# A change to a kernel

A Trainium2 kernel in raw Bass. Each change is traced through the code before it is run; then its result is given, and at the end why.

## The inputs

From the reference program:

~~~python
kernel_name = 'mk_decoder_postln_d2_seqx_r4_9e2a17'
~~~

The reference program's inputs, by name, type and shape:

~~~text
x: float32 [16, 128, 256]
ctx_512: float32 [16, 128, 128]
itok_BxS2xS_0_7: int32 [16, 128, 128]
L0_attn_w_attn: float32 [256, 768]
L0_attn_b_attn: float32 [768]
L0_attn_w_proj: float32 [256, 256]
L0_attn_b_proj: float32 [256]
L0_xattn_proj_in: float32 [8, 512, 256]
L0_xattn_proj_out: float32 [8, 256, 512]
L0_ffn_q_w: float32 [256, 256]
L0_ffn_k_w: float32 [256, 256]
L0_ffn_v_w: float32 [256, 256]
L0_ffn_out_w: float32 [256, 256]
L0_ffn_gate_w: float32 [256, 256]
L0_ffn_gate_b: float32 [256]
L0_ffn_scale_w: float32 [16, 16]
L0_ffn_n1_g: float32 [256]
L0_ffn_n1_b: float32 [256]
L0_ffn_n2_g: float32 [256]
L0_ffn_n2_b: float32 [256]
L0_ffn_moe_gate_w: float32 [256, 8]
L0_ffn_moe_gate_b: float32 [8]
L0_ffn_w1: float32 [8, 256, 512]
L0_ffn_b1: float32 [8, 512]
L0_ffn_ln_g: float32 [8, 512]
L0_ffn_ln_b: float32 [8, 512]
L0_ffn_w2: float32 [8, 512, 256]
L0_ffn_b2: float32 [8, 256]
L0_ffn_res_scale: float32 [8]
L1_attn_w_qkv: float32 [768, 256]
L1_attn_w_out: float32 [256, 256]
L1_attn_b_out: float32 [256]
L1_xattn_Wq: float32 [256, 256]
L1_xattn_bq: float32 [256]
L1_xattn_Wk: float32 [128, 256]
L1_xattn_bk: float32 [256]
L1_xattn_Wv: float32 [128, 256]
L1_xattn_bv: float32 [256]
L1_xattn_Wo: float32 [256, 256]
L1_xattn_bo: float32 [256]
L1_ffn_router_w: float32 [256, 8]
L1_ffn_w_gate: float32 [8, 256, 128]
L1_ffn_w_up: float32 [8, 256, 128]
L1_ffn_w_down: float32 [8, 128, 256]
L1_ffn_ws_gate: float32 [256, 256]
L1_ffn_ws_up: float32 [256, 256]
L1_ffn_ws_down: float32 [256, 256]
~~~

## The kernel

This version passes the check below. Parts that the changes do not touch are left out, as marked.

~~~python
from contextlib import ExitStack
import concourse.bass as bass
import concourse.mybir as mybir
# ... lines 4 to 9 stand in the diff
ACT = mybir.ActivationFunctionType
AX = mybir.AxisListType
P = 128
NB = 16
D = 256
KT = D // P
# ... lines 16 to 20 left out
E = 8
HID = 512
HC = HID // P
F1 = 128
GB = 4
NGR = NB // GB
TOK = NB * P
SLOTS = (TOK + E * (P - 1)) // P
UNITS = E + D // F1
ROW = 2 * D + 4
EPS = 1e-5
BIG = 1e30
CAUSAL, SCALED, ROTARY, CROSS = range(4)
# ... lines 34 to 39 left out
def wait(eng, sem, value):
    if isinstance(value, int) and value <= 0:
        return
    eng.wait_ge(sem, value)
# ... lines 44 to 52 left out
def program(nc, t, out):
    ctx = ExitStack()
    with ctx:
        def sb(name, shape, dt=F32):
            return ctx.enter_context(nc.sbuf_tensor(name, shape, dt))
        def sem(name):
            return ctx.enter_context(nc.semaphore(name))
        def dram(name, shape, dt=F32):
            return nc.dram_tensor(name, shape, dt).ap()
        x1 = dram("x1_dram", [NB, P, D])
        x2 = dram("x2_dram", [NB, P, D])
        xr = dram("xr_dram", [NB, P, D])
        x3_rows = dram("x3_dram", [TOK, D])
# ... lines 66 to 69 left out
        X_IN = [t["x"], x2, x3, x4]
        X_OUT = [x1, xr, x4, x5]
        bank = [ctx.enter_context(nc.psum_tensor(f"bank{i}", [P, 512], F32)) for i in range(8)]
        QKB, VB, OTB, TB = bank[0], bank[1], bank[2], bank[3]
        SB = [bank[4], bank[5]]
        PTB = [bank[6], bank[7]]
# ... lines 76 to 83 stand in the diff
        v = [sb(f"v_{i}", [P, H, HP]) for i in range(2)]
        wqkv = sb("wqkv", [P, 4, KT, 3 * D])
        wo = sb("wo", [P, 4, KT, D])
        gatew = sb("gatew", [P, KT, D])
        bqkv = sb("bqkv", [P, 2, 3 * D])
        bout = sb("bout", [P, 4, D])
        scalew = sb("scalew", [P, D])
# ... lines 91 to 101 stand in the diff
        n2g = sb("n2g", [P, D])
        n2b = sb("n2b", [P, D])
        ones = sb("ones", [P, P])
# ... lines 105 to 113 left out
        x_stored = [sem(f"x_stored_{i}") for i in range(2)]
# ... lines 115 to 141 left out
        passed = sem("passed")
# ... lines 143 to 148 left out
        gated_done = sem("gated_done")
        gatedT_made = sem("gatedT_made")
# ... lines 151 to 171 stand in the diff
        r_logit_made = sem("r_logit_made")
        r_logit_kept = sem("r_logit_kept")
# ... lines 174 to 191 left out
        t_y = sem("t_y")
# ... lines 193 to 213 left out
        f_ln = sem("f_ln")
        f_done = sem("f_done")
# ... lines 216 to 224 stand in the diff
                (n2g[:], t["n2_g"]), (n2b[:], t["n2_b"]), (blog[:], t["b_log"]), (descend[:], t["descend"]), (ascend[:], t["ascend"]),
                (iotas[:].rearrange("p e b -> p (e b)"), t["iotas"]), (slotn[:].rearrange("p s e -> p (s e)"), t["slotn"]),
                (keepmask[:].rearrange("p e b -> p (e b)"), t["keepmask"])]
        LOADED = 16 * (len(consts) + len(rows))
        with nc.Block() as block:
            @block.sync
            def _(sp):
# ... lines 232 to 237 left out
            def _(dve):
                dve.wait_ge(loaded, LOADED)
                dve.tensor_copy(identb[:], ident[:])
                dve.tensor_copy(maskq[:], maskf[:].unsqueeze(1).broadcast_to([P, HG, P]))
            @block.gpsimd
            def _(pool):
                pool.memset(minus_half[:], -0.5).then_inc(init, 1)
# ... lines 245 to 247 left out
                    pool.memset(v[i][:], 0.0).then_inc(init, 1)
                pool.wait_ge(init, 5)
# ... lines 250 to 261 stand in the diff
                return scope.enter_context(nc.sbuf_tensor(f"{name}_{stage}", shape, dt))
            x = [sb(f"x_{i}", [P, D]) for i in range(2)]
# ... lines 264 to 288 left out
            gated = sb("gated", [P, D])
            TL, TR = TB[:, 0:D], TB[:, D:2 * D]
            def attention_sp(sp, stage):
                src, dst = X_IN[stage], X_OUT[stage]
                def load(a):
                    wait(sp, xT_made, a.n - 1)
                    wait(sp, xb_done, a.n - 1)
                    sp.dma_start(x[a.p][:], src[bass.ds(a.b, 1)].rearrange("a p n -> (a p) n")).then_inc(x_loaded[a.p], 16)
                    if stage == CROSS:
                        sp.dma_start(cx[a.p][:], t["ctx"][bass.ds(a.b, 1)].rearrange("a p n -> (a p) n")).then_inc(x_loaded[a.p], 16)
                def store(a):
                    sp.wait_ge(ln_done, a.n + 1)
                    sp.dma_start(dst[bass.ds(a.b, 1)].rearrange("a p n -> (a p) n"), xo[a.p][:]).then_inc(x_stored[a.p], 16)
# ... lines 302 to 459 left out
            def attention_dve(dve, stage):
# ... lines 461 to 568 left out
                def normalise(l):
# ... lines 570 to 572 left out
                    if stage == SCALED:
                        dve.tensor_scalar(tmpb[:, 0:D], y[:], mv[:, 0:1], rstd[:], ALU.subtract, ALU.mult).then_inc(n1_step, 1)
                        dve.wait_ge(n1_step, 2 * l.b + 1)
                        dve.tensor_tensor(tmpb[:, D:2 * D], tmpb[:, 0:D], n1g[:], ALU.mult).then_inc(n1_step, 1)
                        dve.wait_ge(n1_step, 2 * l.b + 2)
                        dve.tensor_tensor(xo[l.p][:], tmpb[:, D:2 * D], n1b[:], ALU.add).then_inc(ln_done, 1)
                    else:
                        dve.tensor_scalar(xo[l.p][:], y[:], mv[:, 0:1], rstd[:], ALU.subtract, ALU.mult).then_inc(ln_done, 1)
# ... lines 581 to 583 left out
            def attention_pool(pool, stage):
                def step(a, c, l):
                    if a:
                        pool.wait_ge(x_loaded[a.p], x_count(a, stage))
                        wait(pool, res_done, a.n - 1)
                        pool.tensor_tensor(xb[a.p][:], x[a.p][:], bout[:, stage, :], ALU.add).then_inc(xb_done, 1)
                    if l:
                        pool.wait_ge(ln_step, 3 * l.n + 3)
                        wait(pool, ln_done, l.n)
                        pool.tensor_tensor(rstd[:], var[:], minus_half[:, 0:1], ALU.pow).then_inc(rstd_done, 1)
                attention_steps(pool, stage, step)
            with nc.Block() as block:
                @block.sync
                def _(sp):
                    attention_sp(sp, stage)
                @block.tensor
                def _(pe):
                    attention_pe(pe, stage)
                @block.scalar
                def _(act):
                    for dst, src in prefetch:
                        act.dma_start(dst[:], src).then_inc(big_loaded, 16)
                    attention_act(act, stage)
                @block.vector
                def _(dve):
                    attention_dve(dve, stage)
                @block.gpsimd
                def _(pool):
# ... lines 612 to 757 stand in the diff
            def sb(name, shape, dt=F32):
                return scope.enter_context(nc.sbuf_tensor(name, shape, dt))
# ... lines 760 to 763 left out
            with nc.Block() as block:
                @block.sync
                def _(sp):
                    def load(g, i):
                        sp.dma_start(xin[i][:], xr[bass.ds(g * GB, GB)].rearrange("b p n -> p b n")).then_inc(r_loaded[i], 16)
                    load(0, 0)
                    load(1, 1)
# ... lines 771 to 775 left out
                def _(pool):
                    pool.memset(fill[:], 0.0).then_inc(r_meta, 1)
                    pool.wait_ge(r_meta, 1)
                    pool.memset(fill[:].bitcast(I32)[:, 2 * D + 1:2 * D + 2], TOK).then_inc(r_meta, 1)
# ... lines 780 to 784 left out
                    pool.iota(meta[:].bitcast(I32)[:, :, 1], pattern=[[P, NB]], base=0, channel_multiplier=1).then_inc(r_meta, 1)
                    pool.wait_ge(filled, 16)
                @block.tensor
                def _(pe):
# ... lines 789 to 804 left out
                def _(act):
# ... lines 806 to 812 left out
                def _(dve):
# ... lines 814 to 826 left out
            flat = lambda a: a[:].rearrange("p a b -> p (a b)")
            over = lambda a: a[:].unsqueeze(2).broadcast_to([P, NB, E])
            down = descend[:].unsqueeze(1).broadcast_to([P, NB, E])
            with nc.Block() as block:
                @block.vector
                def _(dve):
# ... lines 833 to 876 left out
                def _(act):
# ... lines 878 to 880 left out
                def _(pe):
                    pe.wait_ge(r_step, R_ONEHOT)
                    pe.matmul(bank[0][:, 0:E * NB], lower[:], flat(onehot), start=True, stop=True).then_inc(r_rank, 1)
                    pe.matmul(bank[1][:, 0:E * NB], ones[:], flat(onehot), start=True, stop=True).then_inc(r_rank, 1)
            rowt = [sb(f"rowt_{i}", [P, ROW]) for i in range(2)]
            idx = [sb(f"idx_{i}", [P, 1], U32) for i in range(2)]
            with nc.Block() as block:
                @block.sync
                def _(sp):
                    def load(b, i):
                        sp.dma_start(rowt[i][:, 0:D], xr[bass.ds(b, 1)].rearrange("a p n -> (a p) n")).then_inc(row_loaded[i], 16)
                        sp.dma_start(rowt[i][:, D:2 * D], x2[bass.ds(b, 1)].rearrange("a p n -> (a p) n")).then_inc(row_loaded[i], 16)
# ... lines 893 to 899 left out
                def _(dve):
                    def put(b, i):
                        dve.tensor_copy(rowt[i][:, 2 * D:ROW].unsqueeze(1), meta[:, bass.ds(b, 1), :]).then_inc(row_meta, 1)
                        dve.tensor_copy(idx[i][:], posu[:, bass.ds(b, 1)]).then_inc(row_meta, 1)
                    put(0, 0)
                    put(1, 1)
                    with dve.Fori(0, NB // 2 - 1) as j:
                        for u in range(2):
                            dve.wait_ge(row_sent[u], j * 16 + 16)
                            dve.sem_inc(passed, 1)
                            put(j * 2 + (2 + u), u)
                @block.gpsimd
                def _(pool):
                    with pool.Fori(0, NB // 2) as j:
                        for u in range(2):
                            pool.wait_ge(row_loaded[u], j * 32 + 32)
                            pool.wait_ge(row_meta, j * 4 + (2 * u + 2))
                            pool.sem_inc(passed, 1)
                            pool.indirect_dma_start(out=routed[:, :], out_offset=bass.IndirectOffsetOnAxis(ap=idx[u][:, 0:1], axis=0),
                                                    in_=rowt[u][:], in_offset=None).then_inc(row_sent[u], 16)
# ... lines 920 to 926 stand in the diff
            rowt = [sb(f"t_row_{i}", [P, ROW]) for i in range(4)]
            b1t = [sb(f"t_b1_{i}", [P, HID]) for i in range(4)]
            b2t = [sb(f"t_b2_{i}", [P, D]) for i in range(4)]
            part = [sb(f"t_par_{i}", [P, 2 * HC + 1]) for i in range(4)]
            xTt = sb("t_xT", [P, KT, P])
            hb = sb("t_hb", [P, HID])
            hn = [sb(f"t_hn_{i}", [P, HID]) for i in range(2)]
            hT = sb("t_hT", [P, HC, P])
# ... lines 935 to 953 left out
            with nc.Block() as block:
                @block.sync
                def _(sp):
                    def load(n, i, turn):
                        e = sp.value_load(se[0:1, bass.ds(n, 1)], min_val=0, max_val=E - 1)
                        wait(sp, t_end, n * 6 - 21)
                        sp.dma_start(rowt[i][:], routed[bass.ds(n * P, P), :]).then_inc(t_loaded[i], 16)
                        sp.dma_start(b1t[i][:], t["b1"][bass.ds(e, 1)].rearrange("a n -> (a n)").partition_broadcast(P)).then_inc(t_loaded[i], 16)
                        sp.dma_start(b2t[i][:], t["b2"][bass.ds(e, 1)].rearrange("a n -> (a n)").partition_broadcast(P)).then_inc(t_loaded[i], 16)
                        sp.dma_start(part[i][:], t["par"][bass.ds(e, 1)].rearrange("a p n -> (a p) n")).then_inc(t_loaded[i], 16)
# ... lines 964 to 971 left out
                def _(pool):
                    def step(x, a, c, d):
                        if a:
# ... lines 975 to 977 left out
                            pool.tensor_tensor(rs1[:], var1[:], minus_half[:, 0:1], ALU.pow).then_inc(t_rs1, 1)
                        if d:
# ... lines 980 to 982 left out
                            pool.tensor_tensor(rs3[:], var3[:], minus_half[:, 0:1], ALU.pow).then_inc(t_rs3, 1)
                        if c:
                            n, i, turn = c
                            pool.wait_ge(t_y, n * 7 + (Y_C + 7))
                            pool.tensor_tensor(rs2[:], var2[:], minus_half[:, 0:1], ALU.pow).then_inc(t_rs2, 1)
                        if d:
                            n, i, turn = d
                            pool.wait_ge(t_z, n + 1)
                            pool.sem_inc(passed, 1)
                            pool.indirect_dma_start(out=x3_rows[:, :], out_offset=bass.IndirectOffsetOnAxis(
                                ap=token[i][:, 0:1], axis=0), in_=z[i % 2][:], in_offset=None,
                                bounds_check=TOK - 1, oob_is_err=False).then_inc(t_sent[i], 16)
                        if c:
# ... lines 996 to 998 left out
                            pool.tensor_tensor(xpb[:], rowt[i][:, D:2 * D], n2b[:], ALU.add).then_inc(t_xb, 1)
                    steps(pool, step)
                    for i in range(4):
# ... lines 1002 to 1008 stand in the diff
                            e = pe.value_load(se[0:1, bass.ds(n, 1)], min_val=0, max_val=E - 1)
                            pe.wait_ge(t_xT_kept, n + 1)
                            wait(pe, t_h, n * 4 - 7)
                            for k in range(KT):
                                ins = pe.matmul(HB[i % 2][:], xTt[:, k, :], wa[:, k, bass.ds(e, 1), :].rearrange("p a n -> p (a n)"),
                                                start=k == 0, stop=k == KT - 1)
                            ins.then_inc(t_h_made, 1)
                        if c:
                            n, i, turn = c
                            pe.wait_ge(t_hn, n + 1)
                            wait(pe, t_gelu, n * HC - HC)
                            for k in range(HC):
# ... lines 1021 to 1029 left out
                        if c:
                            n, i, turn = c
                            e = pe.value_load(se[0:1, bass.ds(n, 1)], min_val=0, max_val=E - 1)
                            pe.wait_ge(t_gelu, n * HC + HC)
                            wait(pe, t_y, n * 7 + (Y_C - 12))
# ... lines 1035 to 1040 left out
                def _(act):
# ... lines 1042 to 1056 left out
                def _(dve):
# ... lines 1058 to 1068 left out
                    def step(x, a, c, d):
                        if a:
                            n, i, turn = a
                            first = chain(t_h, n * 4)
# ... lines 1073 to 1093 left out
                        if c:
                            n, i, turn = c
                            x1r, wsum = rowt[i][:, 0:D], rowt[i][:, 2 * D:2 * D + 1]
                            dve.tensor_copy(token[i][:], rowt[i][:].bitcast(U32)[:, 2 * D + 1:2 * D + 2]).then_inc(t_y, 1)
# ... lines 1098 to 1108 left out
                        if a:
# ... lines 1110 to 1112 left out
                            dve.tensor_scalar(hn[m % 2][:], hb[:], mvt[:, 0:1], rs1[:], ALU.subtract, ALU.mult).then_inc(t_hn, 1)
                        if c:
                            middle(lambda: dve.bn_stats(st2[:], res[:]))
                        if d:
# ... lines 1117 to 1119 left out
                            dve.tensor_scalar(z[m % 2][:], w3[:], mv3[:, 0:1], rs3[:], ALU.subtract, ALU.mult).then_inc(t_z, 1)
                        if c:
                            middle(lambda: aggregate(mv2, st2))
                            middle(lambda: dve.tensor_scalar(var2[:], mv2[:, 1:2], EPS, None, ALU.add))
# ... lines 1124 to 1130 stand in the diff
            xg = sb("xg", [P, GB, D])
            xres = sb("xres", [P, GB, D])
            xgT = sb("xgT", [P, KT, GB * P])
# ... lines 1134 to 1136 left out
            hid = [sb(f"hid_{i}", [P, GB * P]) for i in range(2)]
            yg = sb("yg", [P, GB, D])
            xog = sb("xog", [P, GB, D])
            stg = sb("stg", [P, GB, 6])
            mvg = sb("mvg", [P, GB, 2])
            varg = sb("varg", [P, GB])
            rstdg = sb("rstdg", [P, GB])
# ... lines 1144 to 1146 left out
            flat = lambda a: a[:].rearrange("p a b -> p (a b)")
# ... lines 1148 to 1151 left out
            with nc.Block() as block:
                @block.sync
                def _(sp):
                    def group(ap, g):
                        return ap[bass.ds(g * GB, GB)].rearrange("b p n -> p b n")
                    def load(g):
                        sp.wait_ge(f_xres, g + 1)
                        sp.wait_ge(f_xT_made, g * KT + KT)
                        sp.dma_start(xg[:], group(x5, g)).then_inc(f_loaded, 16)
                    def store(g):
                        sp.wait_ge(f_done, g * GB + 2 * GB)
                        sp.dma_start(group(out, g), xog[:]).then_inc(f_stored, 16)
                    load(0)
                    with sp.Fori(0, NGR - 1) as g:
                        load(g + 1)
                        store(g)
                    store(NGR - 1)
                    sp.wait_ge(f_stored, 16 * (NGR + 1))
                @block.gpsimd
                def _(pool):
                    with pool.Fori(0, NGR) as g:
                        pool.wait_ge(f_loaded, g * 16 + 16)
                        pool.wait_ge(f_res, g * GB + GB)
                        pool.sem_inc(passed, 1)
# ... lines 1176 to 1184 stand in the diff
                            for i in range(KT):
                                ins = pe.matmul(GBANK[:], w7g[:, i, k, :], xgT[:, i, :], start=i == 0, stop=i == KT - 1)
                            ins.then_inc(f_gate_made, 1)
                            pe.wait_ge(f_hid, g * UNITS + (k + 3))
                            for i in range(KT):
                                ins = pe.matmul(UBANK[:], w7u[:, i, k, :], xgT[:, i, :], start=i == 0, stop=i == KT - 1)
# ... lines 1191 to 1199 left out
                        def out_product(k):
                            if k == 0:
                                pe.wait_ge(f_res, g * GB + GB)
                            pe.wait_ge(f_hid, g * UNITS + (k + 4))
# ... lines 1204 to 1226 left out
                def _(act):
# ... lines 1228 to 1242 left out
                def _(dve):
                    with dve.Fori(0, NGR) as g:
# ... lines 1245 to 1270 left out
                        dve.tensor_scalar(keep[:], drop[:], -1.0, 1.0, ALU.mult, ALU.add).then_inc(f_keep, 1)
# ... lines 1272 to 1274 left out
                        for k in range(UNITS):
                            dve.wait_ge(f_silu, g * UNITS + (k + 2))
                            dve.wait_ge(f_up_made, g * UNITS + (k + 1))
                            dve.wait_ge(f_o_made, g * UNITS + (k + 1))
                            if k < SHARED:
                                dve.tensor_tensor(hid[k % 2][:], UBANK[:], silu[k % 2][:], ALU.mult).then_inc(f_hid, 1)
                            else:
                                dve.tensor_tensor(prod[k % 2][:], UBANK[:], silu[k % 2][:], ALU.mult).then_inc(f_prod, 1)
                                dve.wait_ge(f_prod, g * E + (k - SHARED + 1))
                                dve.wait_ge(f_wB_kept, g * E + (k - SHARED + 2))
                                dve.tensor_tensor(hid[k % 2][:], prod[k % 2][:], wB[k % 2][:], ALU.mult).then_inc(f_hid, 1)
                        dve.wait_ge(f_o_made, g * UNITS + (UNITS + 2))
                        dve.wait_ge(f_xres, g + 2)
                        for b in range(GB):
                            dve.tensor_tensor(yg[:, b, :], bank[b][:, 0:D], xres[:, b, :], ALU.add).then_inc(f_res, 1)
                        for b in range(GB):
                            dve.wait_ge(f_res, g * GB + (b + 1 + GB))
                            dve.bn_stats(stg[:, b, :], yg[:, b, :]).then_inc(f_ln, 1)
                        dve.wait_ge(f_ln, g * 6 + 4)
                        dve.sem_inc(passed, 1)
                        for b in range(GB):
                            ins = dve.bn_aggr(mvg[:, b, :], stg[:, b, :])
                        ins.then_inc(f_ln, 1)
                        dve.wait_ge(f_ln, g * 6 + 5)
                        dve.tensor_scalar(varg[:], mvg[:, :, 1], EPS, None, ALU.add).then_inc(f_ln, 1)
                        dve.wait_ge(f_rstd, g + 1)
                        dve.wait_ge(f_stored, g * 16 + 16)
                        for b in range(GB):
# ... lines 1303 to 1320 stand in the diff
        return w.reshape(w.shape[0] // P, P, w.shape[1]).transpose(1, 0, 2)
    wqkv = np.zeros((P, 4, KT, 3 * D), np.float32)
    wqkv[:, 0] = kt(g["L0_attn_w_attn"])
    for i, n in enumerate(("q", "k", "v")):
# ... lines 1325 to 1331 left out
    masked = np.where(key > query, -BIG, 0.0).astype(np.float32)
    inv_freq = (1.0 / 10000.0 ** (np.arange(0, DK, 2, dtype=np.float32) / DK)).astype(np.float32)
    freqs = np.arange(P, dtype=np.float32)[:, None] * inv_freq[None, :]
    def expert_in(w):
# ... lines 1336 to 1347 stand in the diff
        "w7d": np.concatenate([g["L1_ffn_ws_down"].reshape(D // F1, F1, D), g["L1_ffn_w_down"]]).transpose(1, 0, 2),
        "w7r": kt(g["L1_ffn_router_w"]), "wlog": kt(g["L0_ffn_moe_gate_w"]), "b_log": g["L0_ffn_moe_gate_b"],
        "n2_g": g["L0_ffn_n2_g"], "n2_b": g["L0_ffn_n2_b"],
        "ones": np.ones((P, P), np.float32), "lower": np.triu(np.ones((P, P), np.float32), 1),
# ... lines 1352 to 1355 left out
        "x": g["x"], "ctx": g["ctx_512"], "itok": g["itok_BxS2xS_0_7"],
# ... lines 1357 to 1376 left out
~~~

## The check

Each version is built for the chip and then run in the instruction-level simulator with its race detector on. The run must end, and the outputs must be finite and agree with the reference within bounds. A version can fail by a data race, a semaphore race, a deadlock, NaN or inf, wrong values, a read of memory that it has not written, or a refusal by the build. The simulator fills memory that was never written with NaN and refuses most reads of bytes that still belong to an earlier tile.

## Change 1, to the kernel above

~~~diff
--- before.py
+++ after.py
@@ -4,6 +4,7 @@
 import numpy as np
 F32 = mybir.dt.float32
 BF16 = mybir.dt.bfloat16
+F32R = mybir.dt.float32r
 I32 = mybir.dt.int32
 U32 = mybir.dt.uint32
 ALU = mybir.AluOpType
@@ -76,8 +77,7 @@
         ident = sb("ident", [P, P])
         identb = sb("identb", [P, P], BF16)
         maskq = sb("maskq", [P, HG, P], BF16)
-        maskf = sb("maskf", [P, P])
-        minus_half = sb("minus_half", [P, 4])
+        minus_half = sb("minus_half", [P, NB])
         cosb = sb("cosb", [P, DK // 2])
         sinb = sb("sinb", [P, 2, DK // 2])
         qk = sb("qk", [P, 2, H, HP])
@@ -91,11 +91,6 @@
         gateb = sb("gateb", [P, D])
         n1g = sb("n1g", [P, D])
         n1b = sb("n1b", [P, D])
-        wa = sb("wa", [P, KT, E, HID])
-        wb = sb("wb", [P, E, HC, D])
-        w7g = sb("w7g", [P, KT, UNITS, F1])
-        w7u = sb("w7u", [P, KT, UNITS, F1])
-        w7d = sb("w7d", [P, UNITS, D])
         w7r = sb("w7r", [P, KT, E])
         wlog = sb("wlog", [P, KT, E])
         blog = sb("blog", [P, E])
@@ -151,21 +146,29 @@
         gatedT_kept = sem("gatedT_kept")
         n1_step = sem("n1_step")
         big_loaded = sem("big_loaded")
-        e_loaded = sem("e_loaded")
+        e_loaded = [sem(f"e_loaded_{g}") for g in range(NGR)]
+        e_ctx = sem("e_ctx")
+        e_wloaded = sem("e_wloaded")
         e_stored = sem("e_stored")
         e_xT_made = sem("e_xT_made")
         e_gate_made = sem("e_gate_made")
         e_z_made = sem("e_z_made")
         e_o_made = sem("e_o_made")
-        e_xT_kept = sem("e_xT_kept")
+        e_xTh = sem("e_xTh")
         e_gate_kept = sem("e_gate_kept")
+        e_hi = sem("e_hi")
+        e_xTl = sem("e_xTl")
+        e_itokf = sem("e_itokf")
+        e_number = sem("e_number")
         e_masked = sem("e_masked")
-        e_hid = sem("e_hid")
-        e_res = sem("e_res")
+        e_tmp = sem("e_tmp")
+        e_lo = sem("e_lo")
+        e_acc = sem("e_acc")
         e_ln = sem("e_ln")
-        e_xres = sem("e_xres")
+        e_done = sem("e_done")
+        e_whi = sem("e_whi")
+        e_wlo = sem("e_wlo")
         e_rstd = sem("e_rstd")
-        e_done = sem("e_done")
         r_loaded = [sem(f"r_loaded_{i}") for i in range(2)]
         r_xT_made = sem("r_xT_made")
         r_xT_kept = sem("r_xT_kept")
@@ -216,9 +219,10 @@
         f_xres = sem("f_xres")
         f_rstd = sem("f_rstd")
         rope_step = sem("rope_step")
+        start = ExitStack()
+        maskf = start.enter_context(nc.sbuf_tensor("maskf", [P, P], F32))
         consts = [(ident, t["ident"]), (maskf, t["maskq"]), (cosb, t["cos"]), (sinb, t["sin"]), (wqkv, t["wqkv"]), (wo, t["wo"]), (gatew, t["gatew"]),
                   (wlog, t["wlog"]), (w7r, t["w7r"]), (ones, t["ones"]), (lower, t["lower"])]
-        big = [(wa, t["wa0"]), (wb, t["wb0"]), (w7g, t["w7g"]), (w7u, t["w7u"]), (w7d, t["w7d"])]
         rows = [(bqkv[:, 0, :], t["b_qkv0"]), (bqkv[:, 1, :], t["b_qkv3"]), (bout[:, 0, :], t["b_o0"]),
                 (bout[:, 2, :], t["b_o2"]), (bout[:, 3, :], t["b_o3"]), (scalew[:], t["scale_w"]),
                 (gateb[:], t["gate_b"]), (n1g[:], t["n1_g"]), (n1b[:], t["n1_b"]),
@@ -250,12 +254,13 @@
                 for i in range(2):
                     pool.memset(v[i][:, :, DK:DK + 1], 1.0).then_inc(init, 1)
                 pool.wait_ge(init, 7)
-                for s_, credit in ((x_stored[0], 16), (x_stored[1], 16), (t_y, 14), (e_xres, 1), (e_xT_made, KT), (e_masked, E), (e_res, GB), (e_done, GB), (e_stored, 16),
-                                   (e_gate_kept, 1), (e_xT_kept, 1), (e_hid, 5), (e_o_made, 2), (e_gate_made, 2),
+                for s_, credit in ((x_stored[0], 16), (x_stored[1], 16), (t_y, 14), (e_o_made, 2), (e_gate_made, 2), (e_gate_kept, 1),
+                                   (e_tmp, 2), (e_lo, 2), (e_acc, 8), (e_wlo, 2),
                                    (r_xT_kept, 1), (r_logit_kept, 1), (r_logit_made, 2),
                                    (f_xres, 1), (f_xT_made, KT), (f_res, GB), (f_done, GB), (f_stored, 16), (f_xT_kept, 1), (f_wB_kept, 1),
                                    (f_silu, 1), (f_hid, 3), (f_o_made, 2), (f_logit_made, 1), (f_wB_made, 1), (f_exp, 1)):
                     pool.sem_inc(s_, credit)
+        start.close()
         def attention(stage, prefetch):
             scope = ExitStack()
             def sb(name, shape, dt=F32):
@@ -612,146 +617,208 @@
                     attention_pool(pool, stage)
             scope.close()
         R_ONEHOT, R_DIFF = 12, 13
-        Y_C = 14
-        MASK_C, GATE_C, HID_C, O_C = 2, 1, 5, 2
+        Y_C, O_C, GATE_C, KEPT_C, TMP_C, LO_C, ACC_C, WLO_C = 14, 2, 2, 1, 2, 2, 8, 2
+        STEP = 2 * NGR
         def experts0():
             scope = ExitStack()
             def sb(name, shape, dt=F32):
                 return scope.enter_context(nc.sbuf_tensor(name, shape, dt))
-            xg = sb("xg", [P, GB, D])
-            xres = sb("xres", [P, GB, D])
-            xgT = sb("xgT", [P, KT, GB * P])
-            ctxg = sb("ctxg", [P, GB, P])
-            itokg = sb("itokg", [P, GB, P], I32)
+            acc = sb("acc", [P, NB, D])
+            xTh, xTl = (sb(f"xT_{n}", [P, KT, TOK], F32R) for n in ("high", "low"))
+            ctxs = sb("ctxs", [P, TOK])
+            itok = sb("itok", [P, TOK], I32)
+            itokf = itok[:].bitcast(F32)
+            number = [sb(f"number_{i}", [P, 1]) for i in range(2)]
+            w_raw = sb("w_raw", [P, KT * HID])
+            wah, wal = ([sb(f"wa_{n}_{i}", [P, KT, HID], F32R) for i in range(2)] for n in ("high", "low"))
+            wbh, wbl = ([sb(f"wb_{n}_{i}", [P, HC, D], F32R) for i in range(2)] for n in ("high", "low"))
             masked = [sb(f"masked_{i}", [P, GB * P]) for i in range(2)]
             gateB = [sb(f"gateB_{i}", [P, GB * P]) for i in range(2)]
-            hid = [sb(f"hid_{i}", [P, HC, GB * P]) for i in range(2)]
-            yg = sb("yg", [P, GB, D])
-            xog = sb("xog", [P, GB, D])
-            stg = sb("stg", [P, GB, 6])
-            mvg = sb("mvg", [P, GB, 2])
-            varg = sb("varg", [P, GB])
-            rstdg = sb("rstdg", [P, GB])
-            def group(ap, g):
-                return ap[bass.ds(g * GB, GB)].rearrange("b p n -> p b n")
+            hidden = [sb(f"hidden_{i}", [P, GB * P]) for i in range(2)]
+            hidh, hidl = ([sb(f"hid_{n}_{i}", [P, HC, GB * P], F32R) for i in range(2)] for n in ("high", "low"))
+            stg = sb("stg", [P, NB, 6])
+            mvg = sb("mvg", [P, NB, 2])
+            varg = sb("varg", [P, NB])
+            rstdg = sb("rstdg", [P, NB])
+            def cols(g):
+                return slice(g * GB * P, (g + 1) * GB * P)
+            def flat(a):
+                return a.rearrange("p a b -> p (a b)")
             with nc.Block() as block:
                 @block.sync
                 def _(sp):
-                    def load(g):
-                        sp.wait_ge(e_xres, g + 1)
-                        sp.wait_ge(e_xT_made, g * KT + KT)
-                        sp.dma_start(xg[:], group(x1, g)).then_inc(e_loaded, 16)
-                        sp.wait_ge(e_masked, g * E + E)
-                        sp.dma_start(ctxg[:], group(t["ctx"], g)).then_inc(e_loaded, 16)
-                        sp.dma_start(itokg[:], group(t["itok"], g)).then_inc(e_loaded, 16)
-                    def store(g):
-                        sp.wait_ge(e_done, g * GB + 2 * GB)
-                        sp.dma_start(group(x2, g), xog[:]).then_inc(e_stored, 16)
+                    for g in range(NGR):
+                        sp.dma_start(acc[:, g * GB:(g + 1) * GB, :], x1[g * GB:(g + 1) * GB].rearrange("b p n -> p b n")).then_inc(e_loaded[g], 16)
+                    def load(e):
+                        for i, w in enumerate(("wa0", "wb0")):
+                            sp.wait_ge(e_wlo, e * 2 + (i + WLO_C))
+                            sp.dma_start(w_raw[:], t[w][bass.ds(e, 1)].rearrange("a p n -> (a p) n")).then_inc(e_wloaded, 16)
                     load(0)
-                    with sp.Fori(0, NGR - 1) as g:
-                        load(g + 1)
-                        store(g)
-                    store(NGR - 1)
-                    sp.wait_ge(e_stored, 16 * (NGR + 1))
+                    sp.dma_start(ctxs[:].rearrange("p (b n) -> p b n", b=NB), t["ctx"].rearrange("b p n -> p b n")).then_inc(e_ctx, 16)
+                    sp.dma_start(itok[:].rearrange("p (b n) -> p b n", b=NB), t["itok"].rearrange("b p n -> p b n")).then_inc(e_ctx, 16)
+                    with sp.Fori(0, E - 1) as e:
+                        load(e + 1)
+                    for g in range(NGR):
+                        sp.wait_ge(e_done, (g + 1) * GB)
+                        sp.dma_start(x2[g * GB:(g + 1) * GB].rearrange("b p n -> p b n"), acc[:, g * GB:(g + 1) * GB, :]).then_inc(e_stored, 16)
+                    sp.wait_ge(e_stored, 16 * NGR)
                 @block.gpsimd
                 def _(pool):
-                    with pool.Fori(0, NGR) as g:
-                        pool.wait_ge(e_loaded, g * 48 + 48)
-                        pool.wait_ge(e_res, g * GB + GB)
-                        pool.sem_inc(passed, 1)
-                        pool.tensor_copy(xres[:], xg[:]).then_inc(e_xres, 1)
-                        pool.wait_ge(e_ln, g * 6 + 6)
-                        pool.wait_ge(e_done, g * GB + GB)
-                        pool.tensor_tensor(rstdg[:], varg[:], minus_half[:], ALU.pow).then_inc(e_rstd, 1)
+                    def split(e, i, last):
+                        pool.wait_ge(e_o_made, last)
+                        for k, (high, low) in enumerate(((wah, wal), (wbh, wbl))):
+                            pool.wait_ge(e_wloaded, e * 32 + (16 * k + 16))
+                            pool.sem_inc(passed, 1)
+                            pool.tensor_copy(flat(high[i][:]), w_raw[:]).then_inc(e_whi, 1)
+                            pool.wait_ge(e_whi, e * 2 + (k + 1))
+                            pool.tensor_tensor(flat(low[i][:]), w_raw[:], flat(high[i][:].bitcast(F32)), ALU.subtract).then_inc(e_wlo, 1)
+                    split(0, 0, O_C)
+                    with pool.Fori(0, E // 2 - 1) as j:
+                        for u in range(2):
+                            split(j * 2 + (u + 1), 1 - u, j * STEP + (u * NGR + O_C))
+                    split(E - 1, 1, (E - 2) * NGR + O_C)
+                    pool.wait_ge(e_ln, 2 * NB + 1)
+                    pool.tensor_tensor(rstdg[:], varg[:], minus_half[:], ALU.pow).then_inc(e_rstd, 1)
                 @block.tensor
                 def _(pe):
-                    pe.wait_ge(big_loaded, 16 * len(big))
-                    with pe.Fori(0, NGR) as g:
-                        def gates(e):
-                            pe.wait_ge(e_masked, g * E + (E + e + 1))
-                            pe.wait_ge(e_gate_kept, g * E + (e + 1))
-                            pe.matmul(bank[6][:], ones[:], masked[e % 2][:], start=True, stop=True).then_inc(e_gate_made, 1)
-                        def first(e):
+                    def gates(m, i):
+                        pe.wait_ge(e_masked, m + 1)
+                        pe.wait_ge(e_gate_kept, m + 1)
+                        pe.matmul(bank[6][:], ones[:], masked[i % 2][:], start=True, stop=True).then_inc(e_gate_made, 1)
+                    def first(m, e, i):
+                        u, g = i // NGR, i % NGR
+                        if g == 0:
+                            pe.wait_ge(e_whi, e * 2 + 2)
+                            pe.wait_ge(e_wlo, e * 2 + (2 + WLO_C))
+                        for c in range(HC):
+                            z = bank[4 + c % 2]
+                            pe.wait_ge(e_tmp, m * HC + (c - 1 + TMP_C))
+                            w = slice(c * P, (c + 1) * P)
+                            for k in range(KT):
+                                pe.matmul(z[:], wah[u][:, k, w], xTh[:, k, cols(g)], start=k == 0, stop=False)
+                                pe.matmul(z[:], wah[u][:, k, w], xTl[:, k, cols(g)], start=False, stop=False)
+                                ins = pe.matmul(z[:], wal[u][:, k, w], xTh[:, k, cols(g)], start=False, stop=k == KT - 1)
+                            ins.then_inc(e_z_made, 1)
+                    def second(m, i):
+                        u = i // NGR
+                        pe.wait_ge(e_hi, m * HC + HC)
+                        pe.wait_ge(e_lo, m * HC + (HC + LO_C))
+                        pe.wait_ge(e_acc, m * 2 + (ACC_C - 2))
+                        for b in range(GB):
+                            o = bank[2 * (i % 2) + b // 2][:, (b % 2) * D:(b % 2 + 1) * D]
+                            w = slice(b * P, (b + 1) * P)
                             for c in range(HC):
-                                z = bank[4 + c % 2]
-                                pe.wait_ge(e_hid, g * (E * HC) + (e * HC + c - 1 + HID_C))
-                                for k in range(KT):
-                                    ins = pe.matmul(z[:], wa[:, k, e, c * P:(c + 1) * P], xgT[:, k, :], start=k == 0, stop=k == KT - 1)
-                                ins.then_inc(e_z_made, 1)
-                        def second(e):
-                            if e == 0:
-                                pe.wait_ge(e_res, g * GB + GB)
-                            pe.wait_ge(e_hid, g * (E * HC) + (e * HC + HC + HID_C))
+                                pe.matmul(o, hidh[i % 2][:, c, w], wbh[u][:, c, :], start=c == 0, stop=False)
+                                pe.matmul(o, hidh[i % 2][:, c, w], wbl[u][:, c, :], start=False, stop=False)
+                                ins = pe.matmul(o, hidl[i % 2][:, c, w], wbh[u][:, c, :], start=False, stop=c == HC - 1)
+                        ins.then_inc(e_o_made, 1)
+                    for g in range(NGR):
+                        pe.wait_ge(e_loaded[g], 16)
+                        for k in range(KT):
+                            n = g * KT + k
+                            wait(pe, e_xTl, n - 3)
                             for b in range(GB):
-                                for c in range(HC):
-                                    ins = pe.matmul(bank[b][:, 0:D], hid[e % 2][:, c, b * P:(b + 1) * P], wb[:, e, c, :],
-                                                    start=e == 0 and c == 0, stop=e == E - 1 and c == HC - 1)
-                            ins.then_inc(e_o_made, 1)
-                        pe.wait_ge(e_loaded, g * 48 + 48)
-                        for k in range(KT):
-                            pe.wait_ge(e_xT_kept, g * KT + (k + 1))
-                            for b in range(GB):
-                                ins = pe.transpose(bank[7][:, b * P:(b + 1) * P], xg[:, b, k * P:(k + 1) * P], ident[:])
+                                ins = pe.transpose(bank[n % 4][:, b * P:(b + 1) * P], acc[:, g * GB + b, k * P:(k + 1) * P], ident[:])
                             ins.then_inc(e_xT_made, 1)
-                        gates(0)
-                        pe.wait_ge(e_xT_kept, g * KT + (KT + 1))
-                        for e in range(E):
-                            first(e)
-                            if e + 1 < E:
-                                gates(e + 1)
-                            if e:
-                                second(e - 1)
-                        second(E - 1)
+                    gates(0, 0)
+                    pe.wait_ge(e_xTl, KT * NGR)
+                    with pe.Fori(0, E // 2) as j:
+                        for i in range(STEP):
+                            m = j * STEP + i
+                            first(m, j * 2 + i // NGR, i)
+                            gates(m + 1, i + 1)
+                            if i:
+                                second(j * STEP + (i - 1), i - 1)
+                        second(j * STEP + (STEP - 1), STEP - 1)
                 @block.scalar
                 def _(act):
-                    with act.Fori(0, NGR) as g:
-                        for k in range(KT):
-                            act.wait_ge(e_xT_made, g * KT + (k + 1 + KT))
-                            act.wait_ge(e_o_made, g * E + O_C)
-                            act.copy(xgT[:, k, :], bank[7][:]).then_inc(e_xT_kept, 1)
-                        for e in range(E):
-                            act.wait_ge(e_gate_made, g * E + (e + 1 + MASK_C))
-                            act.wait_ge(e_hid, g * (E * HC) + (e * HC - HC + HID_C))
-                            act.copy(gateB[e % 2][:], bank[6][:]).then_inc(e_gate_kept, 1)
+                    def keep_gates(m, i):
+                        act.wait_ge(e_gate_made, m + (1 + GATE_C))
+                        act.wait_ge(e_tmp, m * HC + (TMP_C - HC))
+                        act.copy(gateB[i % 2][:], bank[6][:]).then_inc(e_gate_kept, 1)
+                    for n in range(KT * NGR):
+                        act.wait_ge(e_xT_made, n + 1)
+                        act.copy(xTh[:, n % KT, cols(n // KT)], bank[n % 4][:]).then_inc(e_xTh, 1)
+                    act.wait_ge(e_gate_made, 1 + GATE_C)
+                    act.copy(gateB[0][:], bank[6][:]).then_inc(e_gate_kept, 1)
+                    with act.Fori(0, E // 2) as j:
+                        for i in range(STEP):
+                            m = j * STEP + i
+                            act.wait_ge(e_o_made, m + (O_C - 1))
+                            for c in range(HC):
+                                act.wait_ge(e_tmp, m * HC + (c + 1 + TMP_C))
+                                act.copy(hidh[i % 2][:, c, :], hidden[c % 2][:]).then_inc(e_hi, 1)
+                            keep_gates(m + 1, i + 1)
                 @block.vector
                 def _(dve):
-                    with dve.Fori(0, NGR) as g:
-                        def mask(e):
-                            if e == 0:
-                                dve.wait_ge(e_loaded, g * 48 + 48)
-                            dve.wait_ge(e_gate_made, g * E + (e - 1 + MASK_C))
-                            dve.scalar_tensor_tensor(masked[e % 2][:], itokg[:].rearrange("p b s -> p (b s)"), float(e),
-                                                     ctxg[:].rearrange("p b s -> p (b s)"), ALU.is_equal, ALU.mult).then_inc(e_masked, 1)
-                        mask(0)
-                        mask(1)
-                        for e in range(E):
-                            dve.wait_ge(e_gate_kept, g * E + (e + 1 + GATE_C))
-                            dve.wait_ge(e_o_made, g * E + (e - 1 + O_C))
-                            for c in range(HC):
-                                dve.wait_ge(e_z_made, g * (E * HC) + (e * HC + c + 1))
-                                dve.scalar_tensor_tensor(hid[e % 2][:, c, :], bank[4 + c % 2][:], 0.0, gateB[e % 2][:],
-                                                         ALU.max, ALU.mult).then_inc(e_hid, 1)
-                            if e + 2 < E:
-                                mask(e + 2)
-                        dve.wait_ge(e_o_made, g * E + (E + O_C))
-                        dve.wait_ge(e_xres, g + 2)
-                        for b in range(GB):
-                            dve.tensor_tensor(yg[:, b, :], bank[b][:, 0:D], xres[:, b, :], ALU.add).then_inc(e_res, 1)
-                        for b in range(GB):
-                            dve.wait_ge(e_res, g * GB + (b + 1 + GB))
-                            dve.bn_stats(stg[:, b, :], yg[:, b, :]).then_inc(e_ln, 1)
-                        dve.wait_ge(e_ln, g * 6 + 4)
-                        dve.sem_inc(passed, 1)
-                        for b in range(GB):
-                            ins = dve.bn_aggr(mvg[:, b, :], stg[:, b, :])
-                        ins.then_inc(e_ln, 1)
-                        dve.wait_ge(e_ln, g * 6 + 5)
-                        dve.tensor_scalar(varg[:], mvg[:, :, 1], EPS, None, ALU.add).then_inc(e_ln, 1)
-                        dve.wait_ge(e_rstd, g + 1)
-                        dve.wait_ge(e_stored, g * 16 + 16)
-                        for b in range(GB):
-                            dve.tensor_scalar(xog[:, b, :], yg[:, b, :], mvg[:, b, 0:1], rstdg[:, b:b + 1],
-                                              ALU.subtract, ALU.mult).then_inc(e_done, 1)
+                    def mask(m, i):
+                        u, g = i // NGR % 2, i % NGR
+                        dve.wait_ge(e_gate_made, m + (GATE_C - 1))
+                        dve.scalar_tensor_tensor(masked[i % 2][:], itokf[:, cols(g)], number[u][:], ctxs[:, cols(g)],
+                                                 ALU.is_equal, ALU.mult).then_inc(e_masked, 1)
+                    def gated(m, i, c):
+                        dve.wait_ge(e_z_made, m * HC + (c + 1))
+                        dve.wait_ge(e_lo, m * HC + (c - 1 + LO_C))
+                        dve.scalar_tensor_tensor(hidden[c % 2][:], bank[4 + c % 2][:], 0.0, gateB[i % 2][:],
+                                                 ALU.max, ALU.mult).then_inc(e_tmp, 1)
+                    def low(m, i, c):
+                        dve.wait_ge(e_hi, m * HC + (c + 1))
+                        dve.tensor_tensor(hidl[i % 2][:, c, :], hidden[c % 2][:], hidh[i % 2][:, c, :].bitcast(F32), ALU.subtract).then_inc(e_lo, 1)
+                    def add(m, i, h):
+                        if h == 0:
+                            dve.wait_ge(e_o_made, m + (1 + O_C))
+                            dve.wait_ge(e_acc, m * 2 + (ACC_C - 6))
+                        b = i % NGR * GB + 2 * h
+                        dve.tensor_tensor(flat(acc[:, b:b + 2, :]), flat(acc[:, b:b + 2, :]), bank[2 * (i % 2) + h][:], ALU.add).then_inc(e_acc, 1)
+                    for u in range(2):
+                        dve.memset(number[u][:], float(u)).then_inc(e_number, 1)
+                    for n in range(KT * NGR):
+                        dve.wait_ge(e_xTh, n + 1)
+                        dve.tensor_tensor(xTl[:, n % KT, cols(n // KT)], bank[n % 4][:], xTh[:, n % KT, cols(n // KT)].bitcast(F32),
+                                          ALU.subtract).then_inc(e_xTl, 1)
+                    dve.wait_ge(e_ctx, 32)
+                    dve.tensor_copy(itokf, itok[:]).then_inc(e_itokf, 1)
+                    dve.wait_ge(e_itokf, 1)
+                    dve.wait_ge(e_number, 2)
+                    mask(0, 0)
+                    with dve.Fori(0, E // 2) as j:
+                        for i in range(STEP):
+                            m = j * STEP + i
+                            dve.wait_ge(e_gate_kept, m + (1 + KEPT_C))
+                            dve.wait_ge(e_o_made, m + (O_C - 1))
+                            gated(m, i, 0)
+                            gated(m, i, 1)
+                            low(m, i, 0)
+                            if i >= 2:
+                                add(j * STEP + (i - 2), i - 2, 0)
+                            gated(m, i, 2)
+                            low(m, i, 1)
+                            if i >= 2:
+                                add(j * STEP + (i - 2), i - 2, 1)
+                            gated(m, i, 3)
+                            low(m, i, 2)
+                            if (i + 1) % NGR == 0:
+                                dve.wait_ge(e_number, j * 2 + ((i + 1) // NGR + 1))
+                            mask(m + 1, i + 1)
+                            low(m, i, 3)
+                            if i % NGR == 2:
+                                dve.wait_ge(e_masked, m + 2)
+                                dve.tensor_scalar(number[i // NGR][:], number[i // NGR][:], 2.0, None, ALU.add).then_inc(e_number, 1)
+                        for i in (STEP - 2, STEP - 1):
+                            for h in range(2):
+                                add(j * STEP + i, i, h)
+                    dve.wait_ge(e_acc, E * NGR * 2 + ACC_C)
+                    for b in range(NB):
+                        dve.bn_stats(stg[:, b, :], acc[:, b, :]).then_inc(e_ln, 1)
+                    dve.wait_ge(e_ln, NB)
+                    for b in range(NB):
+                        dve.bn_aggr(mvg[:, b, :], stg[:, b, :]).then_inc(e_ln, 1)
+                    dve.wait_ge(e_ln, 2 * NB)
+                    dve.tensor_scalar(varg[:], mvg[:, :, 1], EPS, None, ALU.add).then_inc(e_ln, 1)
+                    dve.wait_ge(e_rstd, 1)
+                    for b in range(NB):
+                        dve.tensor_scalar(acc[:, b, :], acc[:, b, :], mvg[:, b, 0:1], rstdg[:, b:b + 1],
+                                          ALU.subtract, ALU.mult).then_inc(e_done, 1)
             scope.close()
         def routing(posu, meta, se):
             scope = ExitStack()
@@ -920,7 +987,7 @@
                     for i in range(2):
                         pool.wait_ge(row_sent[i], 16 * (NB // 2))
             scope.close()
-        def slots(se):
+        def slots(se, wa, wb):
             scope = ExitStack()
             def sb(name, shape, dt=F32):
                 return scope.enter_context(nc.sbuf_tensor(name, shape, dt))
@@ -1002,7 +1069,7 @@
                         pool.wait_ge(t_sent[i], 16 * ((SLOTS - 1 - i) // 4 + 1))
                 @block.tensor
                 def _(pe):
-                    pe.wait_ge(big_loaded, 16 * (len(big) + 2))
+                    pe.wait_ge(big_loaded, 16 * 2)
                     def step(x, a, c, d):
                         if a:
                             n, i, turn = a
@@ -1124,7 +1191,7 @@
                     steps(dve, step)
             scope.close()
         ROUTER = 19
-        def experts1():
+        def experts1(w7g, w7u, w7d):
             scope = ExitStack()
             def sb(name, shape, dt=F32):
                 return scope.enter_context(nc.sbuf_tensor("f_" + name, shape, dt))
@@ -1176,9 +1243,10 @@
                         pool.tensor_copy(xres[:], xg[:]).then_inc(f_xres, 1)
                         pool.wait_ge(f_ln, g * 6 + 6)
                         pool.wait_ge(f_done, g * GB + GB)
-                        pool.tensor_tensor(rstdg[:], varg[:], minus_half[:], ALU.pow).then_inc(f_rstd, 1)
+                        pool.tensor_tensor(rstdg[:], varg[:], minus_half[:, 0:GB], ALU.pow).then_inc(f_rstd, 1)
                 @block.tensor
                 def _(pe):
+                    pe.wait_ge(big_loaded, 16 * 5)
                     with pe.Fori(0, NGR) as g:
                         def in_products(k):
                             pe.wait_ge(f_silu, g * UNITS + (k + 1))
@@ -1303,18 +1371,23 @@
                             dve.tensor_scalar(xog[:, b, :], yg[:, b, :], mvg[:, b, 0:1], rstdg[:, b:b + 1],
                                               ALU.subtract, ALU.mult).then_inc(f_done, 1)
             scope.close()
-        attention(CAUSAL, big)
+        attention(CAUSAL, [])
         experts0()
-        attention(SCALED, [(wa, t["wa1"]), (wb, t["wb1"])])
         with ExitStack() as scope:
+            wa = scope.enter_context(nc.sbuf_tensor("wa", [P, KT, E, HID], F32))
+            wb = scope.enter_context(nc.sbuf_tensor("wb", [P, E, HC, D], F32))
             posu = scope.enter_context(nc.sbuf_tensor("posu", [P, NB], U32))
             meta = scope.enter_context(nc.sbuf_tensor("meta", [P, NB, ROW - 2 * D], F32))
             se = scope.enter_context(nc.sbuf_tensor("se", [P, SLOTS], I32))
+            attention(SCALED, [(wa, t["wa1"]), (wb, t["wb1"])])
             routing(posu, meta, se)
-            slots(se)
+            slots(se, wa, wb)
         attention(ROTARY, [])
-        attention(CROSS, [])
-        experts1()
+        with ExitStack() as scope:
+            w7g, w7u = (scope.enter_context(nc.sbuf_tensor(n, [P, KT, UNITS, F1], F32)) for n in ("w7g", "w7u"))
+            w7d = scope.enter_context(nc.sbuf_tensor("w7d", [P, UNITS, D], F32))
+            attention(CROSS, [(w7g, t["w7g"]), (w7u, t["w7u"]), (w7d, t["w7d"])])
+            experts1(w7g, w7u, w7d)
 def host_layout(inputs):
     g = {k: np.asarray(a) for k, a in inputs.items()}
     def kt(w):
@@ -1336,12 +1409,14 @@
         return w.reshape(w.shape[0], -1, P, w.shape[2]).transpose(2, 1, 0, 3)
     def expert_out(w):
         return w.reshape(w.shape[0], -1, P, w.shape[2]).transpose(2, 0, 1, 3)
+    def by_expert(w):
+        return w.reshape(w.shape[0], -1, P, w.shape[2]).transpose(0, 2, 1, 3).reshape(w.shape[0], P, -1)
     def shared_in(w):
         return w.reshape(D, D // F1, F1).transpose(1, 0, 2)
     par = np.concatenate([g["L0_ffn_ln_g"].reshape(E, HC, P).transpose(0, 2, 1), g["L0_ffn_ln_b"].reshape(E, HC, P).transpose(0, 2, 1),
                           np.broadcast_to(g["L0_ffn_res_scale"][:, None, None], (E, P, 1))], 2)
     t = {
-        "wa0": expert_in(g["L0_xattn_proj_in"].transpose(0, 2, 1)), "wb0": expert_out(g["L0_xattn_proj_out"].transpose(0, 2, 1)),
+        "wa0": by_expert(g["L0_xattn_proj_in"].transpose(0, 2, 1)), "wb0": by_expert(g["L0_xattn_proj_out"].transpose(0, 2, 1)),
         "wa1": expert_in(g["L0_ffn_w1"]), "wb1": expert_out(g["L0_ffn_w2"]), "b1": g["L0_ffn_b1"], "b2": g["L0_ffn_b2"], "par": par,
         "w7g": expert_in(np.concatenate([shared_in(g["L1_ffn_ws_gate"]), g["L1_ffn_w_gate"]])),
         "w7u": expert_in(np.concatenate([shared_in(g["L1_ffn_ws_up"]), g["L1_ffn_w_up"]])),
~~~

### Trace

1. Hunks in order.
- `F32R` is added.
- `maskf` moves to a short scope `start`; `minus_half` becomes `[P, NB]`.
- `wa`, `wb`, `w7g`, `w7u`, `w7d` leave the kernel-wide allocation.
- The `e_*` semaphores and their credits are reworked; list `big` goes.
- `experts0` is rewritten: experts outside, groups inside, `acc` in SBUF, each matmul in `first` and `second` as three F32R products.
- `slots` and `experts1` take weights as arguments, with `big_loaded` waits 32 and 80; `minus_half[:, 0:GB]` replaces the whole tile.
- The tail allocates the weights around the stages that use them; the host lays `wa0`/`wb0` out by expert.

2. Does `experts0` fit? Lines giving `H`, `HP`, `HG`, `DK` are left out. Taking H·HP = 512, HG = 4 and DK = 32 as an estimate, the kernel-wide tiles come to about 64,448 bytes: `wqkv` 24,576, `wo` 8,192, `bqkv` 6,144, `bout` 4,096, `qk` and `v` 8,192, the rest about 13,250.
   The new scope: `acc` 16,384; `xTh`+`xTl` 32,768; `ctxs` 8,192; `itok` 8,192; `w_raw` 4,096; `wah`/`wal` 16,384; `wbh`/`wbl` 16,384; `masked`, `gateB`, `hidden` 12,288; `hidh`/`hidl` 32,768; statistics 640; `number` 8, or 64 if padded. That is 148,104 to 148,160.
   The sum is near 212,600 against 208 KiB = 212,992, the usable figure the Trainium skill's SBUF page gives approximately. It fits by a few hundred bytes on this estimate, and freeing `maskf` (512) is what makes it fit. Some risk remains because the head sizes are unseen.

3. Is `maskf` still in use when its bytes return? Its only printed reader is `dve.tensor_copy(maskq[:], maskf[:]...)` in the initial block, and `start.close()` follows that block. It is the last tile entered before the close, so the release is in stack order.

4. Weight staging. `load(0)` waits `e_wlo` 2 (credit), then 3, after pool's first low part. `load(1)` waits 4 and 5, so `w_raw` is never overwritten before both readers finish. Pool waits `e_wloaded` 16, then 32; only one load is in flight, so the counts are sound.
   Is a weight buffer overwritten early? `split(2, 0, 6)` needs four `second` products over credit 2, which is all of expert 0. Middle: `split(3, 1, 10)` needs eight. Last: `split(7, 1, 26)` needs 24, experts 0 to 5. `first` waits `e_whi` e·2+2 and `e_wlo` e·2+4, so both halves are complete. The low subtraction waits `e_whi` before reading `high`. Closed.

5. Transposes. For n = 0..7, PE writes `bank[n % 4]`; at n = 4 it waits `e_xTl` 1. ACT copies after `e_xT_made` n+1, and DVE subtracts after `e_xTh` n+1, so the two never read one bank at once. `pe.wait_ge(e_xTl, KT * NGR)` covers all of `xTh` and `xTl` before `first`, and frees banks 0 to 3 for `second`.

6. Gate masks. `itok` is converted in place, element on element, and `e_itokf` is waited. `mask(0,0)` waits `e_gate_made` 1 against credit 2. `mask(2)` needs 3, gate 0 finished reading `masked[0]`. PE `gates(1)` waits `e_gate_kept` 2, so bank 6 has been copied out. `keep_gates(2)` waits `e_tmp` 6, four uses of `gateB[0]` over credit 2.
   Is `number` advanced too early? At i = 2, `mask(3)` is the last use of `number[0]`, and `e_masked` m+2 = 4 says it is done. At i = 7 the wait is 2j+3, reached by that update. At i = 3 it is 2j+2, the earlier update of `number[1]`. The values give 0,2,4,6 and 1,3,5,7. The extra mask, gate and copy at m = 32 match one another and are unused.

7. Hidden buffers. `gated(0,c=2)` waits `e_lo` 3, so `low(0)` has freed `hidden[0]`; `low` waits `e_hi`, so ACT has finished too. For m = 1, c = 0 the wait is 5, `low(0,2)` done. PE writes bank 4 again at c = 2 after `e_tmp` 3, and at m = 1, c = 0 after 5. `hidh`/`hidl` at m = 2 wait `e_o_made` 3, meaning `second(0)` is finished. Closed on each engine.

8. Output banks. `second` uses banks 0,1 for even i and 2,3 for odd i. At m = 2 it waits `e_acc` 10: credit 8 plus both adds of m = 0. At m = 7 it waits 20, adds through m = 5, which DVE issues within iteration i = 7.
   Two output halves share a bank, and the second `start` clears bits, not data; the first half's group has already ended, so nothing later accumulates into it. The PSUM page of the Trainium skill says exactly that only bits are cleared.
   `add(4)` waits `e_acc` 10, the previous write to the same four blocks. Safe.

9. Can the engines form a cycle? For iteration m, PE runs `first(m)`, then `gates(m+1)`, which needs `mask(m+1)`. DVE reaches that after `gated(3)` and `low(2)`, needing only `first(m)` and ACT's copies. ACT then keeps gate m+1, and DVE starts m+1. DVE needs `e_o_made` m+1, which is `second(m-2)`, issued by PE in iteration m-1. At a loop's end `add(7)` needs 10, `second(7)`, which needs only DVE's `low(7,3)` and adds 0 to 5. Pool's `split(2)` depends on `second(3)`, not on work after it. No cycle appears.

10. Epilogue. Adds finish at 8 + 64 = 72, the awaited value. `e_ln` goes 16, 32, 33; pool waits 33; DVE waits `e_rstd`. `acc` is normalised in place after its statistics are complete, and each store waits `(g+1)*GB`. `e_stored` lost its credit and the final wait is 16·NGR, consistent. Register waits before `tensor_copy` on pool keep the `passed` increment; the new `bn_aggr` waits are constants outside a loop.

11. F32R legality. Every F32R matmul operand is written under an F32R output by pool, ACT or DVE; readers for subtraction use `bitcast(F32)`. The fp32 transposes and gate matmul remain fp32 on both sides. No DVE instruction has two PSUM inputs, and pool touches none. High·high, high·low and low·high keep nearly full precision. Layout: `by_expert` gives `[E, P, KT*HID]` and `[E, P, HC*D]`, both 1024 wide, with k or c outermost, matching the flat copies.

12. Late weights. `big_loaded` reaches 32 after SCALED and 80 after CROSS; PE waits 32 in `slots`, 80 in `experts1`, each the full total issued so far. The tiles stay alive through their scopes, and the earlier tenants ended with finished blocks.

13. No ordering fault was found. The riskiest new access is `second` rewriting banks that `add` reads, closed by `pe.wait_ge(e_acc, m * 2 + (ACC_C - 2))`. The remaining doubt is the tight space total with unseen head sizes, then acceptance of F32R outputs from pool. The forecast is that the version passes.

Verdict before the run: it passes the check (chance of passing: 80 in 100).

### Result

The version passed the check.

## Why change 1 passed

A near version failed with a semaphore race:

~~~text
SemaphoreRace: PE (I-1723) waits for semaphore $146 e_loaded >= 16, which can be met by SP (I-1587) (incremented it to 16) and also by SP (I-1590) (incremented it to 64): on hardware the wait may pass after either.
~~~

From that version to this one:

~~~diff
--- before.py
+++ after.py
@@ -147,5 +147,5 @@
         n1_step = sem("n1_step")
         big_loaded = sem("big_loaded")
-        e_loaded = sem("e_loaded")
+        e_loaded = [sem(f"e_loaded_{g}") for g in range(NGR)]
         e_ctx = sem("e_ctx")
         e_wloaded = sem("e_wloaded")
@@ -649,5 +649,5 @@
                 def _(sp):
                     for g in range(NGR):
-                        sp.dma_start(acc[:, g * GB:(g + 1) * GB, :], x1[g * GB:(g + 1) * GB].rearrange("b p n -> p b n")).then_inc(e_loaded, 16)
+                        sp.dma_start(acc[:, g * GB:(g + 1) * GB, :], x1[g * GB:(g + 1) * GB].rearrange("b p n -> p b n")).then_inc(e_loaded[g], 16)
                     def load(e):
                         for i, w in enumerate(("wa0", "wb0")):
@@ -714,5 +714,5 @@
                         ins.then_inc(e_o_made, 1)
                     for g in range(NGR):
-                        pe.wait_ge(e_loaded, 16 * (g + 1))
+                        pe.wait_ge(e_loaded[g], 16)
                         for k in range(KT):
                             n = g * KT + k
~~~

The easiest break is the start of `experts0`. SP issues four loads into `acc` back to back, with no wait between them, and PE transposes each group as soon as its own load is announced. The passing version gives each load its own semaphore, `e_loaded[g]`, and PE waits `pe.wait_ge(e_loaded[g], 16)`. Only that load can bring the count to 16.

The near version put all four loads on one `e_loaded` and waited `16 * (g + 1)`. Its message names that pair: PE (I-1723) waits for 16, which SP (I-1587) can meet and SP (I-1590), the increment to 64, can also meet. The rule that decides the case is that an increment which a wait did not count, but which can fill its count, races with it when it is ordered neither after the wait nor after the increments that the wait counted.

The DMA page of the Trainium skill gives the hardware reason. Up to 16 engines finish a DMA independently, so early completions of a later DMA can fill the count of an earlier one, and the page advises one semaphore per in-flight slot. By that page the first transposes could have read parts of `acc` not yet landed (chip: not run).

The other shared counts differ. `e_ctx` and `e_stored` are awaited only at their full totals, 32 and 64, and `e_wloaded` has one load in flight because SP waits on `e_wlo` before each.

The trace in hindsight. The recounts of steps 4 to 10 hold: for example, `split(7, 1, 26)` needs 24 products, and the additions end at 8 + 64 = 72.

The reasons are incomplete. Step 5 follows the transposes through `e_xT_made`, `e_xTh` and `e_xTl` but leaves out `e_loaded[g]`, the wait the near version got wrong. Step 13 named the `second`/`add` bank reuse as riskiest instead, which is sound but is not what the near run tested.

Step 2 rested on guessed head sizes, since the lines giving `H`, `HP`, `HG` and `DK` are left out. The result settles that the tiles fit and that the build accepts the F32R outputs from Pool.

To carry over. When a change issues several DMAs without waits between them, check that each partial wait has its own semaphore; a shared one is safe to wait on only where every increment that the wait does not count is ordered after the wait or after the increments that it counts.
